# Two-layer graph network with attention and expert feed-forward blocks

A Trainium2 kernel in raw Bass, and a series of changes to it. Each change is traced through the code, then its result is given.

The kernel keeps 1250 node rows in `x_res` as ten tiles of 125 and runs two layers on them. Layer 0 normalises the rows, builds a dense adjacency from one-hot matmuls over edge pairs, applies attention, and sends each row to two of eight experts; layer 1 adds a graph hop, a second attention and one picked expert. The expert stage loops over slots of 128 rows: sync loads `slot_r`, tensor transposes it and multiplies by `w1_sb` and `w2_sb`, scalar applies Gelu into `hid`, vector adds `b2_sb` into `y_sb`, and sync stores it. Expert weights sit in two halves chosen by `e % 2`, and gpsimd reloads a half once expert `e - 2` has finished. Semaphores, most of them counted by slot number, order the expert stage, with slot counts and bases read into registers from `table_i`.

## The inputs

The reference program's inputs, by name, type and shape:

~~~text
x: float32 [1250, 512]
src: int32 [20000]
dst: int32 [20000]
L0_gnn_W_l: float32 [512, 512]
L0_gnn_b_l: float32 [512]
L0_gnn_W_r: float32 [512, 512]
L0_mix_w_qkv: float32 [512, 1536]
L0_mix_w_proj: float32 [512, 512]
L0_mix_b_proj: float32 [512]
L0_ffn_gate_w: float32 [512, 8]
L0_ffn_gate_b: float32 [8]
L0_ffn_w1: float32 [8, 512, 1024]
L0_ffn_b1: float32 [8, 1024]
L0_ffn_w2: float32 [8, 1024, 512]
L0_ffn_b2: float32 [8, 512]
L1_gnn_t_emb: float32 [256]
L1_gnn_W: float32 [512, 512]
L1_gnn_b: float32 [512]
L1_gnn_Wt: float32 [256, 512]
L1_gnn_bt: float32 [512]
L1_mix_W_qkv: float32 [1536, 512]
L1_mix_b_qkv: float32 [1536]
L1_mix_W_out: float32 [512, 512]
L1_mix_b_out: float32 [512]
L1_ffn_Wg: float32 [512, 16]
L1_ffn_bg: float32 [16]
L1_ffn_We: float32 [16, 512, 512]
L1_ffn_be: float32 [16, 512]
~~~

## The kernel

This version passes the check below. Parts that the changes do not touch are left out, as marked.

~~~python
from contextlib import ExitStack
import numpy as np
import concourse.bass as bass
from concourse import mybir
ALU = mybir.AluOpType
ACT = mybir.ActivationFunctionType
AX = mybir.AxisListType
F32 = mybir.dt.float32
F16 = mybir.dt.float16
BF16 = mybir.dt.bfloat16
I32 = mybir.dt.int32
U32 = mybir.dt.uint32
N, D, EDGES = 1250, 512, 20000
P = 128
TP = 125
NT = N // TP
KB = D // P
CHUNKS = [(0, 500), (500, 500), (1000, 250)]
PAIRS = EDGES // (2 * TP)
H, HD = 8, 64
E0, F0, SLOT = 8, 1024, 128
FB = F0 // P
SLOTS = (2 * N - E0) // SLOT + E0 + 1
SLOTS_SURE = 2 * N // SLOT + 1
E1 = 16
EPS_LN, EPS_ATT = 1e-5, 1e-6
GROUP = 10
GW = GROUP * H
GROUPS = N // GROUP
BATCH = 5
BIG = 1000.0
HALF = NT // 2
class Count:
    def __init__(self, sem):
        self.sem, self.n = sem, 0
# ... lines 36 to 39 left out
class Chain:
    def __init__(self, eng, count):
        self.eng, self.count = eng, count
    def __call__(self, ins):
        self.eng.wait_ge(self.count.sem, self.count.add(ins))
def blocks(w):
    return w.rearrange("(b p) n -> p b n", p=P)
def build(nc, t):
    with ExitStack() as top:
        def sb(name, shape, dt=F32, scope=top):
            return scope.enter_context(nc.sbuf_tensor(name, shape, dt))
        def sem(name):
            return top.enter_context(nc.semaphore(name))
        bank = top.enter_context(nc.psum_tensor("bank", [P, 8, 512], F32))
# ... lines 54 to 77 left out
        slots_x = nc.dram_tensor("slots_x", (SLOTS * SLOT, D), F32, kind="Internal").ap()
        slots_y = nc.dram_tensor("slots_y", (SLOTS * SLOT, D), F32, kind="Internal").ap()
# ... lines 80 to 85 left out
        def layernorm(block, which):
            base = which * NT
            @block.vector
            def _(dve):
                chain = Chain(dve, dve_n)
                for i in range(NT):
                    if which == 0:
                        dve.wait_ge(s_x[i // HALF], 16)
                    nc.vector.bn_stats(stats[:, i], x_res[:, i]).then_inc(s_bn, 1)
                    dve.wait_ge(s_bn, base + i + 1)
                    ins = nc.vector.bn_aggr(moments[:, i], stats[:, i])
                    if i % HALF == HALF - 1:
                        chain(ins)
                        tiles = slice(i + 1 - HALF, i + 1)
                        nc.vector.tensor_scalar(rs_var[:, tiles], moments[:, tiles, 1], EPS_LN, None, ALU.add).then_inc(s_var, 1)
                for c in range(2):
                    tiles = slice(c * HALF, (c + 1) * HALF)
                    dve.wait_ge(s_sqrt, 2 * which + c + 1)
                    refine_rsqrt(chain, rstd[:, tiles], rs_var[:, tiles], rs_root[:, tiles], rs_tmp[:, tiles])
                    for i in range(c * HALF, (c + 1) * HALF):
                        nc.vector.tensor_scalar(xn_r[:, i], x_res[:, i], moments[:, i, 0:1], rstd[:, i:i + 1],
                                                ALU.subtract, ALU.mult).then_inc(s_normed, 1)
            @block.tensor
            def _(pe):
                if which == 0:
                    pe.wait_ge(s_const, 16 * N_CONST)
                for i in range(NT):
                    pe.wait_ge(s_normed, base + i + 1)
                    if i >= 2:
                        pe.wait_ge(s_evac, base + i - 1)
                    for b in range(KB):
                        ins = nc.tensor.transpose(bank[:, i % 2, b * P:b * P + TP], xn_r[:, i, b * P:(b + 1) * P],
                                                  ident[0:TP, 0:TP])
                    ins.then_inc(s_turned, 1)
            @block.scalar
            def _(act):
                for c in range(2):
                    tiles = slice(c * HALF, (c + 1) * HALF)
                    act.wait_ge(s_var, 2 * which + c + 1)
                    nc.scalar.activation(rs_root[:, tiles], rs_var[:, tiles], ACT.Sqrt).then_inc(s_sqrt, 1)
                for i in range(NT):
                    act.wait_ge(s_turned, base + i + 1)
                    nc.scalar.copy(xn_c[:, :, i * TP:(i + 1) * TP],
                                   bank[:, i % 2, :].rearrange("p (b n) -> p b n", b=KB)[:, :, 0:TP]).then_inc(s_evac, 1)
        N_CONST = 7
# ... lines 131 to 135 left out
        with ExitStack() as scope:
# ... lines 137 to 149 left out
            s_hot = [sem("onehot_ready_0"), sem("onehot_ready_1")]
            s_used = [sem("onehot_used_0"), sem("onehot_used_1")]
            s_adj = sem("window_copied")
            s_plan, s_edge_f = sem("plan_ready"), sem("edges_as_floats")
            s_span = sem("span_ready")
            s_spanp = sem("span_turned")
            with nc.Block() as block:
# ... lines 157 to 170 left out
                    fill = slots_x[0:SLOTS * SLOT].rearrange("(p a) d -> p (a d)", p=P)
                    width = 4 * D
                    for c in range(SLOTS // 4):
                        sp.dma_start(fill[:, c * width:(c + 1) * width], zeros[:]).then_inc(s_zfill, 16)
                    spare = slots_y[SLOTS_SURE * SLOT:].rearrange("(p a) d -> p (a d)", p=P)
                    for c in range((SLOTS - SLOTS_SURE) // 4):
                        sp.dma_start(spare[:, c * width:(c + 1) * width], zeros[:]).then_inc(s_zfill, 16)
                    sp.wait_ge(s_zfill, 16 * ((2 * SLOTS - SLOTS_SURE) // 4))
                @block.scalar
                def _(act):
                    for c in range(2):
                        act.dma_start(x_res[:, c * HALF:(c + 1) * HALF],
                                      t["x"].rearrange("(t p) d -> p t d", p=TP)[:, c * HALF:(c + 1) * HALF]).then_inc(s_x[c], 16)
                @block.gpsimd
                def _(pool):
                    nc.gpsimd.memset(zeros[:], 0.0).then_inc(s_zero, 1)
            with nc.Block() as block:
                layernorm(block, 0)
            with nc.Block() as block:
                @block.vector
                def _(dve):
                    chain = Chain(dve, dve_n)
                    nc.vector.memset(zeros16[:], 0.0)
                    chain(nc.vector.memset(ones16[:], 1.0))
                    dve.wait_ge(s_edges, 32)
                    nc.vector.tensor_copy(edge_f[:], edge_i[:]).then_inc(s_edge_f, 1)
                    dve.wait_ge(s_edge_f, 1)
                    chain(nc.vector.tensor_reduce(span[:, 0:1], edge_f[:, 1], AX.X, ALU.min))
                    chain(nc.vector.tensor_reduce(span[:, 1:2], edge_f[:, 1], AX.X, ALU.max))
                    for m in range(2):
                        nc.vector.tensor_scalar(span_w[:, m], ones[0:PAIRS, 0:NT], span[:, m:m + 1], None,
                                                ALU.mult).then_inc(s_span, 1)
                    dve.wait_ge(s_spanp, 1)
                    spans = bank[0:NT, 1, :]
                    w_first, w_last = smallc[0:NT, 0:1], smallc[0:NT, 1:2]
                    pair_no = smallc[0:NT, 8:8 + PAIRS]
                    chain(nc.vector.tensor_scalar(fl1[:], spans[:, P:P + PAIRS], w_first, None, ALU.is_ge))
                    chain(nc.vector.scalar_tensor_tensor(fl2[:], spans[:, 0:PAIRS], w_last, fl1[:], ALU.is_le, ALU.mult))
                    chain(nc.vector.scalar_tensor_tensor(key[:], pair_no, -BIG, fl2[:], ALU.add, ALU.mult))
                    chain(nc.vector.tensor_reduce(plan[:, 0:1], key[:], AX.X, ALU.min))
                    chain(nc.vector.scalar_tensor_tensor(key[:], pair_no, 1.0, fl2[:], ALU.add, ALU.mult))
                    chain(nc.vector.tensor_reduce(plan[:, 1:2], key[:], AX.X, ALU.max))
                    chain(nc.vector.tensor_scalar(plan[:, 0:1], plan[:, 0:1], BIG, PAIRS - 1.0, ALU.add, ALU.min))
                    chain(nc.vector.tensor_tensor(plan[:, 2:3], plan[:, 1:2], plan[:, 0:1], ALU.subtract))
                    nc.vector.tensor_scalar(plan[:, 2:3], plan[:, 2:3], 1.0, None, ALU.max).then_inc(s_span, 1)
                    dve.wait_ge(s_spanp, 2)
                    chain(nc.vector.tensor_copy(plan[:, 3:4], bank[0:NT, 2, 0:1]))
                    for m in range(2):
                        chain(nc.vector.tensor_copy(edge_c[:, m, :, 0:PAIRS], bank[0:TP, 0, :].rearrange(
                            "p (m j u) -> p m j u", m=2, j=2)[:, m, :, 0:PAIRS]))
                    nc.vector.tensor_copy(plan_i[:], plan[:]).then_inc(s_plan, 1)
                    dve.wait_ge(s_plan, 1)
                    for w in range(NT):
                        first = dve.value_load(plan_i[w:w + 1, 0:1], min_val=0, max_val=PAIRS - 1)
                        count = dve.value_load(plan_i[w:w + 1, 2:3], min_val=1, max_val=PAIRS)
                        base = dve.value_load(plan_i[w:w + 1, 3:4], min_val=0, max_val=NT * PAIRS)
                        with dve.Fori(0, count) as i:
                            for j in range(2):
                                dve.wait_ge(s_used[j], base + i)
                                nc.vector.tensor_scalar(onehot_dst[:, j], iota[0:TP, w * TP:(w + 1) * TP],
                                                        edge_c[:, 1, j, bass.ds(first + i, 1)], None,
                                                        ALU.is_equal).then_inc(s_hot[j], 1)
                                nc.vector.tensor_scalar(onehot_src[:, j], iota[0:TP, :],
                                                        edge_c[:, 0, j, bass.ds(first + i, 1)], None,
                                                        ALU.is_equal).then_inc(s_hot[j], 1)
                @block.tensor
                def _(pe):
                    pe.wait_ge(s_edge_f, 1)
                    for m in range(2):
                        for j in range(2):
                            nc.tensor.transpose(bank[0:TP, 0, (2 * m + j) * P:(2 * m + j) * P + PAIRS],
                                                edge_f[:, m, j * TP:(j + 1) * TP], ident[0:PAIRS, 0:PAIRS])
                    pe.wait_ge(s_span, 2)
                    for m in range(2):
                        ins = nc.tensor.matmul(bank[0:NT, 1, m * P:m * P + PAIRS], span_w[:, m],
                                               ident[0:PAIRS, 0:PAIRS], start=True, stop=True)
                    ins.then_inc(s_spanp, 1)
                    pe.wait_ge(s_span, 3)
                    nc.tensor.matmul(bank[0:NT, 2, 0:1], before[0:NT, 0:NT], plan[:, 2:3],
                                     start=True, stop=True).then_inc(s_spanp, 1)
                    pe.wait_ge(s_plan, 1)
                    for w in range(NT):
                        count = pe.value_load(plan_i[w:w + 1, 2:3], min_val=1, max_val=PAIRS)
                        base = pe.value_load(plan_i[w:w + 1, 3:4], min_val=0, max_val=NT * PAIRS)
                        bk = 3 * (w % 2) if w else 3 * (w % 2)
                        if w >= 2:
                            pe.wait_ge(s_adj, w - 1)
                        for b in range(3):
                            nc.tensor.matmul(bank[0:TP, bk + b, :], zeros16[0:TP, 0:TP], zeros16[0:TP, :],
                                             start=True, stop=False, skip_group_check=True)
                        with pe.Fori(0, count) as i:
                            for j in range(2):
                                pe.wait_ge(s_hot[j], 2 * (base + i) + 2)
                                nc.tensor.matmul(bank[0:TP, bk + 2, 2 * P - 1:2 * P], onehot_dst[:, j], ones16[0:TP, 0:1],
                                                 start=False, stop=False, skip_group_check=True)
                                for s in range(NT):
                                    ins = nc.tensor.matmul(
                                        bank[0:TP, bk + s // 4, (s % 4) * P:(s % 4) * P + TP],
                                        onehot_src[:, j, s * TP:(s + 1) * TP], onehot_dst[:, j],
                                        start=False, stop=False, skip_group_check=True)
                                ins.then_inc(s_used[j], 1)
                @block.scalar
                def _(act):
                    act.wait_ge(s_plan, 1)
                    for w in range(NT):
                        count = act.value_load(plan_i[w:w + 1, 2:3], min_val=1, max_val=PAIRS)
                        base = act.value_load(plan_i[w:w + 1, 3:4], min_val=0, max_val=NT * PAIRS)
                        bk = 3 * (w % 2)
                        act.wait_ge(s_used[1], base + count)
                        win = bank[0:TP, bk:bk + 3, :].rearrange("p b (r n) -> p (b r) n", n=P)
                        nc.scalar.copy(adj_t[:, :, w * TP:(w + 1) * TP], win[:, 0:NT, 0:TP])
                        nc.scalar.copy(deg[:, w:w + 1], win[:, NT - 1, P - 1:P]).then_inc(s_adj, 1)
        with ExitStack() as scope:
            agg = wqkv0[:, 0:KB * N].rearrange("p (b n) -> p b n", b=KB)
            q_c = sb("q_c", [P, KB, N], scope=scope)
            qtmp = sb("qtmp", [P, 2, 512], scope=scope)
            kv_r = sb("kv_r", [TP, 2, 2 * D], scope=scope)
            ksum = sb("ksum", [P, KB], scope=scope)
            ksum_h = sb("ksum_h", [P, KB, P], scope=scope)
            kv_h = sb("kv_h", [P, KB, P], scope=scope)
            kvw = w_proj
            rdeg = sb("rdeg", [TP, NT], scope=scope)
            s_q, s_kv, s_min, s_exp, s_qf = (sem(n) for n in ("q_ready", "kv_ready", "min_ready", "exp_ready", "q_feature"))
            s_kf, s_vc, s_acc, s_agg, s_aggc, s_z, s_qz = (sem(n) for n in (
                "k_feature", "v_copied", "kv_summed", "agg_ready", "agg_copied", "z_ready", "q_scaled"))
            s_kvh, s_kvw, s_kvwc, s_out, s_outc = (sem(n) for n in ("kv_masked", "kvw_ready", "kvw_copied", "out_ready", "out_used"))
            s_bp = sem("bias_added")
            NQ = KB * len(CHUNKS)
            with nc.Block() as block:
                @block.gpsimd
                def _(pool):
                    pool.wait_ge(s_w0, 96)
                    for i in range(NT):
                        nc.gpsimd.tensor_tensor(x_res[:, i], x_res[:, i], b_proj[:], ALU.add).then_inc(s_bp, 1)
                @block.tensor
                def _(pe):
                    pe.wait_ge(s_w0, 96)
                    n = 0
                    for m in range(KB):
                        for a, w in CHUNKS:
                            if n >= 2:
                                pe.wait_ge(s_qf, n - 1)
                            for b in range(KB):
                                ins = nc.tensor.matmul(bank[:, n % 2, 0:w], wqkv[:, b, m * P:(m + 1) * P], xn_c[:, b, a:a + w],
                                                       start=b == 0, stop=b == KB - 1)
                            ins.then_inc(s_q, 1)
                            n += 1
                    def kv_sums(i):
                        pe.wait_ge(s_kf, i + 1)
                        pe.wait_ge(s_vc, i + 1)
                        k, v = kv_r[:, i % 2, 0:D], kv_r[:, i % 2, D:2 * D]
                        for m in range(KB):
                            nc.tensor.matmul(bank[:, 6, m * P:(m + 1) * P], v[:, m * P:(m + 1) * P], k[:, m * P:(m + 1) * P],
                                             start=i == 0 and m == 0, stop=i == NT - 1, skip_group_check=True)
                        for m in range(KB):
                            ins = nc.tensor.matmul(bank[:, 7, m:m + 1], k[:, m * P:(m + 1) * P], ones[0:TP, 0:1],
                                                   start=i == 0 and m == 0, stop=i == NT - 1, skip_group_check=True)
                        ins.then_inc(s_acc, 1)
                    for i in range(NT):
                        if i >= 2:
                            pe.wait_ge(s_kf, i - 1)
                            pe.wait_ge(s_vc, i - 1)
                        for g in range(2):
                            for b in range(KB):
                                ins = nc.tensor.matmul(bank[0:TP, 2 + 2 * (i % 2) + g, :], xn_c[:, b, i * TP:(i + 1) * TP],
                                                       wqkv[:, b, (1 + g) * D:(2 + g) * D], start=b == 0, stop=b == KB - 1)
                            ins.then_inc(s_kv, 1)
# ... lines 338 to 453 left out
        with ExitStack() as moe:
# ... lines 455 to 462 left out
            s_w = [sem(f"expert_loaded_{e}") for e in range(E0)]
            s_hd, s_gelu, s_yd, s_ye, s_yst, s_xl, s_xt, s_xr = (sem(n) for n in (
                "hidden_ready", "gelu_ready", "y_ready", "y_added", "y_stored", "slot_loaded", "slot_turned", "slot_columns"))
            def load_expert(eng, e):
                q = e % 2
                eng.dma_start(w1_sb[:, q], blocks(t["L0_ffn_w1"][e])).then_inc(s_w[e], 16)
                eng.dma_start(w2_sb[:, q], blocks(t["L0_ffn_w2"][e])).then_inc(s_w[e], 16)
                eng.dma_start(b1_sb[:, q], t["L0_ffn_b1"][e]).then_inc(s_w[e], 16)
                eng.dma_start(b2_sb[:, q], t["L0_ffn_b2"][e].partition_broadcast(P)).then_inc(s_w[e], 16)
            with ExitStack() as scope:
# ... lines 473 to 484 left out
                with nc.Block() as block:
                    @block.sync
                    def _(sp):
                        sp.dma_start(gate_w[:], blocks(t["L0_ffn_gate_w"])).then_inc(s_gate_w, 16)
                        sp.dma_start(gate_b[:], t["L0_ffn_gate_b"].partition_broadcast(TP)).then_inc(s_gate_w, 16)
                        load_expert(sp, 0)
                        load_expert(sp, 1)
                    @block.tensor
                    def _(pe):
                        pe.wait_ge(s_gate_w, 32)
                        for i in range(NT):
                            for b in range(KB):
                                ins = nc.tensor.matmul(bank[0:TP, 0, i * E0:(i + 1) * E0], xn_c[:, b, i * TP:(i + 1) * TP],
                                                       gate_w[:, b], start=b == 0, stop=b == KB - 1)
                        ins.then_inc(s_lg, 1)
                        pe.wait_ge(s_oh, 2)
                        hot = m01[:].rearrange("p t e -> p (t e)")
                        nc.tensor.matmul(bank[0:TP, 1, 0:NT * E0], before[0:TP, 0:TP], hot, start=True, stop=True)
                        nc.tensor.matmul(bank[0:TP, 2, 0:NT * E0], ones[0:TP, 0:TP], hot, start=True, stop=True).then_inc(s_pre, 1)
                    @block.vector
                    def _(dve):
                        chain = Chain(dve, dve_n)
                        V = nc.vector
                        full = [TP, NT, E0]
                        def over_e(a):
                            return a.unsqueeze(2).to_broadcast(full)
# ... lines 511 to 535 left out
                        chain(V.tensor_tensor(choice[:, 0], r1[:], sm[:], ALU.mult))
                        chain(V.tensor_tensor(choice[:, 1], r2[:], sm[:], ALU.mult))
                        chain(V.memset(tot[:, 0], 0.0))
                        dve.wait_ge(s_pre, 1)
                        for i in range(NT):
                            chain(V.tensor_tensor(tot[:, i + 1], tot[:, i], bank[0:TP, 2, i * E0:(i + 1) * E0], ALU.add))
                        steps = smallc[0:TP, 144:144 + NT].unsqueeze(1).to_broadcast([TP, E0, NT])
                        chain(V.tensor_tensor(gt[:], tot[:, NT].unsqueeze(2).to_broadcast([TP, E0, NT]), steps, ALU.is_gt))
                        chain(V.tensor_reduce(tbl[:, 0, 0:E0], gt[:], AX.X, ALU.add))
                        chain(V.tensor_scalar(tbl[:, 0, 0:E0], tbl[:, 0, 0:E0], 1.0, None, ALU.max))
                        chain(V.memset(tbl[:, 1, 0:1], 0.0))
                        chain(V.memset(tbl[:, 0, E0:E0 + 1], 0.0))
                        for e in range(E0):
                            chain(V.tensor_tensor(tbl[:, 1, e + 1:e + 2], tbl[:, 1, e:e + 1], tbl[:, 0, e:e + 1], ALU.add))
                        chain(V.tensor_copy(table_i[:], tbl[0:1]))
                        pre = bank[0:TP, 1, 0:NT * E0].rearrange("p (t e) -> p t e", e=E0)
                        chain(V.tensor_tensor(rank[:], tot[:, 0:NT], pre, ALU.add))
                        chain(V.scalar_tensor_tensor(rank[:], over_t(tbl[:, 1, 0:E0]), float(SLOT), rank[:], ALU.mult, ALU.add))
                        for c, hot in enumerate((oh1, oh2)):
                            chain(V.tensor_tensor(ky[:], hot[:], rank[:], ALU.mult))
                            chain(V.tensor_reduce(place[:, c], ky[:], AX.X, ALU.add))
                        V.tensor_copy(place_i[:], place[:]).then_inc(s_pl, 1)
                    @block.scalar
                    def _(act):
                        act.wait_ge(s_oh, 1)
                        act_n.add(nc.scalar.activation(pr[:], pr[:], ACT.Exp))
                    @block.gpsimd
                    def _(pool):
                        pool.wait_ge(s_pl, 1)
                        for i in range(NT):
                            for c in range(2):
                                pool.indirect_dma_start(
                                    out=slots_x, out_offset=bass.IndirectOffsetOnAxis(ap=place_i[:, c, i:i + 1], axis=0),
                                    in_=xn_r[:, i], in_offset=None).then_inc(s_sc, 16)
                        pool.wait_ge(s_sc, 16 * 2 * NT)
            with ExitStack() as scope:
                s_free, s_stored = sem("expert_buffers_free"), sem("results_stored")
                slot_r = sb("slot_r", [P, D], scope=scope)
                slot_c = sb("slot_c", [P, KB, P], scope=scope)
                hid = sb("hid", [P, FB, P], scope=scope)
                y_sb = sb("y_sb", [P, D], scope=scope)
                hid_p = bank[:, 4:8, 0:P]
                turn_p = bank[:, 2, :].rearrange("p (b n) -> p b n", b=KB)
                y_p = bank[:, 3, :]
                def expert_slots(eng, e):
                    count = eng.value_load(table_i[0:1, 0, e:e + 1], min_val=1, max_val=NT)
                    base = eng.value_load(table_i[0:1, 1, e:e + 1], min_val=0, max_val=SLOTS - 1)
                    return count, base
                def slot_rows(dram, g):
                    if not isinstance(g, int):
                        g = nc.s_assert_within(g, 0, SLOTS - 1, skip_runtime_bounds_check_because=(
                            "the experts' slots number SLOTS - 1 at most, as their sizes sum to 2 N"))
                    return dram.rearrange("(s p) d -> s p d", p=SLOT)[bass.ds(g, 1)].rearrange("a p d -> (a p) d")
                with nc.Block() as block:
                    @block.gpsimd
                    def _(pool):
                        for e in range(2, E0):
                            count, base = expert_slots(pool, e - 2)
                            pool.wait_ge(s_ye, base + count)
                            pool.sem_inc(s_free, 1)
                            pool.wait_ge(s_free, e - 1)
                            load_expert(pool, e)
                    @block.sync
                    def _(sp):
                        sp.dma_start(slot_r[:], slot_rows(slots_x, 0)).then_inc(s_xl, 16)
                        for e in range(E0):
                            count, base = expert_slots(sp, e)
                            with sp.Fori(0, count) as i:
                                g = base + i
                                sp.wait_ge(s_xt, g + 1)
                                sp.dma_start(slot_r[:], slot_rows(slots_x, g + 1)).then_inc(s_xl, 16)
                                sp.wait_ge(s_ye, g + 1)
                                sp.dma_start(slot_rows(slots_y, g), y_sb[:]).then_inc(s_yst, 16)
                        total = sp.value_load(table_i[0:1, 1, E0:E0 + 1], min_val=E0, max_val=SLOTS - 1)
                        sp.wait_ge(s_yst, 16 * total)
                        sp.sem_inc(s_stored, 1)
                        sp.wait_ge(s_stored, 1)
                    @block.tensor
                    def _(pe):
                        def turn(g):
                            pe.wait_ge(s_xl, 16 * (g + 1))
                            for b in range(KB):
                                ins = nc.tensor.transpose(turn_p[:, b], slot_r[:, b * P:(b + 1) * P], ident[:])
                            ins.then_inc(s_xt, 1)
                        turn(0)
                        for e in range(E0):
                            q = e % 2
                            pe.wait_ge(s_w[e], 64)
                            count, base = expert_slots(pe, e)
                            with pe.Fori(0, count) as i:
                                g = base + i
                                pe.wait_ge(s_xr, g + 1)
                                for f in range(FB):
                                    if f >= 4:
                                        pe.wait_ge(s_gelu, g * FB + f - 3)
                                    for b in range(KB):
                                        ins = nc.tensor.matmul(hid_p[:, f % 4], w1_sb[:, q, b, f * P:(f + 1) * P], slot_c[:, b],
                                                               start=b == 0, stop=b == KB - 1)
                                    ins.then_inc(s_hd, 1)
                                turn(g + 1)
                                pe.wait_ge(s_ye, g)
                                for f in range(FB):
                                    pe.wait_ge(s_gelu, g * FB + f + 1)
                                    ins = nc.tensor.matmul(y_p, hid[:, f], w2_sb[:, q, f], start=f == 0, stop=f == FB - 1)
                                ins.then_inc(s_yd, 1)
                    @block.scalar
                    def _(act):
                        for e in range(E0):
                            q = e % 2
                            act.wait_ge(s_w[e], 64)
                            count, base = expert_slots(act, e)
                            with act.Fori(0, count) as i:
                                g = base + i
                                act.wait_ge(s_yd, g)
                                for f in range(FB):
                                    act.wait_ge(s_hd, g * FB + f + 1)
                                    nc.scalar.activation(hid[:, f], hid_p[:, f % 4], ACT.Gelu,
                                                         bias=b1_sb[:, q, f:f + 1]).then_inc(s_gelu, 1)
                    @block.vector
                    def _(dve):
                        dve.wait_ge(s_xt, 1)
                        nc.vector.tensor_copy(slot_c[:], turn_p).then_inc(s_xr, 1)
                        for e in range(E0):
                            q = e % 2
                            dve.wait_ge(s_w[e], 64)
                            count, base = expert_slots(dve, e)
                            with dve.Fori(0, count) as i:
                                g = base + i
                                dve.wait_ge(s_xt, g + 2)
                                nc.vector.tensor_copy(slot_c[:], turn_p).then_inc(s_xr, 1)
                                dve.wait_ge(s_yd, g + 1)
                                dve.wait_ge(s_yst, 16 * g)
                                nc.vector.tensor_tensor(y_sb[:], y_p, b2_sb[:, q], ALU.add).then_inc(s_ye, 1)
            with ExitStack() as scope:
                got = sb("got", [TP, 4, D], scope=scope)
                s_got = [sem(f"gathered_{q}") for q in range(4)]
                s_mix = sem("gathered_used")
                with nc.Block() as block:
                    @block.gpsimd
                    def _(pool):
                        for n in range(2 * NT):
                            i, c = n // 2, n % 2
                            if n >= 4:
                                pool.wait_ge(s_mix, n - 3)
                            pool.indirect_dma_start(
                                out=got[:, n % 4], out_offset=None, in_=slots_y,
                                in_offset=bass.IndirectOffsetOnAxis(ap=place_i[:, c, i:i + 1], axis=0)).then_inc(s_got[n % 4], 16)
                    @block.vector
                    def _(dve):
                        for n in range(2 * NT):
                            i, c = n // 2, n % 2
                            dve.wait_ge(s_got[n % 4], 16 * (n // 4 + 1))
                            nc.vector.scalar_tensor_tensor(x_res[:, i], got[:, n % 4], choice[:, c, i:i + 1], x_res[:, i],
                                                           ALU.mult, ALU.add).then_inc(s_mix, 1)
                            dve.wait_ge(s_mix, n + 1)
        with ExitStack() as layer1:
            qi = sb("qi", [P, H * N], scope=layer1)
            qi_h = qi[:].rearrange("p (h n) -> p h n", h=H)
            wqkv1 = qi[:, 0:KB * 3 * D].rearrange("p (b n) -> p b n", b=KB)
            w_out = sb("w_out", [P, KB, D], scope=layer1)
            bias_c = sb("bias_c", [P, H + KB], scope=layer1)
            s_w1l, s_wg = sem("layer1_mix_weights"), sem("layer1_gnn_weights")
            with ExitStack() as scope:
                w_g = sb("w_g", [P, KB, D], scope=scope)
                w_t = sb("w_t", [P, 2, D], scope=scope)
                t_emb = sb("t_emb", [P, 2], scope=scope)
                t_rep = sb("t_rep", [P, 2, TP], scope=scope)
                bias3 = sb("bias3", [TP, 3, D], scope=scope)
                bias_r = sb("bias_r", [TP, D], scope=scope)
                dinv = sb("dinv", [TP, NT], scope=scope)
                xw = sb("xw", [TP, NT, D], scope=scope)
                utmp = bias3
                s_dinv, s_te, s_xw, s_xwc, s_hop, s_hopc, s_trep, s_b3 = (sem(n) for n in (
                    "dinv_ready", "time_ready", "xw_ready", "xw_copied", "hop_ready", "hop_used", "time_repeated", "bias_summed"))
                with nc.Block() as block:
                    layernorm(block, 2)
                    @block.sync
                    def _(sp):
                        sp.dma_start(w_g[:], blocks(t["L1_gnn_W"])).then_inc(s_wg, 16)
                        sp.dma_start(w_t[:], blocks(t["L1_gnn_Wt"])).then_inc(s_wg, 16)
                        sp.dma_start(t_emb[:], t["L1_gnn_t_emb"]).then_inc(s_wg, 16)
                        for c, name in enumerate(("L1_gnn_b", "L1_gnn_bt", "L1_mix_b_out")):
                            sp.dma_start(bias3[:, c], t[name].partition_broadcast(TP)).then_inc(s_wg, 16)
                        sp.dma_start(wqkv1, blocks(t["L1_mix_W_qkv"])).then_inc(s_w1l, 16)
                        sp.dma_start(w_out[:], blocks(t["L1_mix_W_out"])).then_inc(s_w1l, 16)
                        sp.dma_start(bias_c[:], t["L1_mix_b_qkv"]).then_inc(s_w1l, 16)
                with nc.Block() as block:
                    @block.tensor
                    def _(pe):
                        pe.wait_ge(s_wg, 96)
# ... lines 726 to 745 left out
                    def _(act):
                        act.wait_ge(s_dinv, 1)
                        nc.scalar.activation(rs_root[:], rs_var[:], ACT.Sqrt).then_inc(s_dinv, 1)
                        act.wait_ge(s_dinv, 3)
                        for i in range(NT):
                            act.wait_ge(s_xw, i + 1)
                            nc.scalar.activation(xw[:, i], bank[0:TP, i % 2, :], ACT.Copy, scale=dinv[:, i:i + 1]).then_inc(s_xwc, 1)
# ... lines 753 to 776 left out
            with ExitStack() as scope:
# ... lines 778 to 794 left out
                def banks3(q):
                    return bank[:, 3 * q:3 * q + 3, :].rearrange("p b (r n) -> p (b r) n", n=256)
                def head_chunks(q):
                    return banks3(q)[:, 0:NC5, 0:CW]
                def by5(a):
                    return a.rearrange("p (c n) -> p c n", c=NC5)
                def by_group(a):
                    return a.rearrange("p (g s) -> p g s", s=GROUP)
                with nc.Block() as block:
# ... lines 804 to 849 left out
                    def _(act):
                        for h in range(H):
                            act.wait_ge(s_qk, h + 1)
                            nc.scalar.activation(by5(qk[:, h, 0:N]), head_chunks(h % 2), ACT.Sigmoid, bias=bias_c[:, h:h + 1],
                                                 accum_out=sums[:, h:h + 1]).then_inc(s_qkc, 1)
                        for h in range(H):
                            act.wait_ge(s_hat, h + 1)
                            if h >= 1:
                                act.wait_ge(s_qt, h)
                                act.wait_ge(s_kt, h)
                            nc.scalar.activation(by5(sg[0:HD]), head_chunks(h % 2)[0:HD], ACT.Sigmoid).then_inc(s_sig, 1)
                            act.wait_ge(s_mx, h + 1)
                            nc.scalar.activation(by5(sg[HD:P]), head_chunks(h % 2)[HD:P], ACT.Exp, bias=smx[HD:P, h:h + 1],
                                                 accum_out=sme[HD:P, h:h + 1]).then_inc(s_ex, 1)
                    @block.vector
                    def _(dve):
                        chain = Chain(dve, dve_n)
                        V = nc.vector
# ... lines 868 to 904 left out
                with nc.Block() as block:
                    NB = GROUPS // BATCH
                    def score_bank(q):
                        return bank[0:GW, q, 0:BATCH * GW].rearrange("p (j n) -> p j n", n=GW)
# ... lines 909 to 946 left out
                    def r_in(n, par):
                        return bank[0:HD, 4 + n % 2, 0:BATCH * GW].rearrange("p (j b c s) -> p c b j s", j=BATCH, b=KB, c=2)[:, par]
# ... lines 949 to 952 left out
                    def _(dve):
                        mask4 = tokmask[0:GW, 0:GW].unsqueeze(1).to_broadcast([GW, BATCH, GW])
                        for n in range(NB):
                            dve.wait_ge(s_pm, n + 1)
                            if n >= 2:
                                dve.wait_ge(s_r, n - 1)
                            nc.vector.tensor_tensor(pm_sb[0:GW, n % 2].rearrange("p (j n) -> p j n", n=GW), score_bank(n % 2), mask4,
                                                    ALU.mult).then_inc(s_pmc, 1)
                            nc.vector.tensor_copy(vg_sb[0:GW, n % 2], bank[0:GW, 2 + n % 2, 0:BATCH * HD]).then_inc(s_vgc, 1)
                        for i in range(NT):
                            dve.wait_ge(s_o, i + 1)
                            nc.vector.tensor_tensor(x_res[:, i], x_res[:, i], bank[0:TP, 6 + i % 2, :], ALU.add).then_inc(s_oc, 1)
                        dve.wait_ge(s_oc, NT)
                    @block.scalar
                    def _(act):
                        for n in range(NB):
                            act.wait_ge(s_r, n + 1)
                            nc.scalar.copy(r_out(n, 0), r_in(n, 0))
                            nc.scalar.copy(r_out(n, 1), r_in(n, 1)).then_inc(s_rc, 1)
            with ExitStack() as scope:
# ... lines 973 to 987 left out
                    def _(sp):
                        sp.dma_start(wg[:], blocks(t["L1_ffn_Wg"])).then_inc(s_g1, 16)
                        sp.dma_start(bg[:], t["L1_ffn_bg"].partition_broadcast(TP)).then_inc(s_g1, 16)
                with nc.Block() as block:
                    @block.sync
                    def _(sp):
                        sp.wait_ge(s_pick, 1)
                        e = sp.value_load(pick_i[0:1, 0:1], min_val=0, max_val=E1 - 1)
                        sp.dma_start(w_e[:], t["L1_ffn_We"][bass.ds(e, 1)].rearrange("a (b p) n -> p (a b) n", p=P)).then_inc(s_we, 16)
                        sp.dma_start(b_e[:], t["L1_ffn_be"][bass.ds(e, 1)].rearrange("a n -> (a n)").partition_broadcast(TP)).then_inc(s_we, 16)
                        for i in range(NT):
                            sp.wait_ge(s_yc, i + 1)
                            sp.dma_start(t["out"][i * TP:(i + 1) * TP, :], x_res[:, i]).then_inc(s_st, 16)
                        sp.wait_ge(s_st, 16 * NT)
                    @block.tensor
                    def _(pe):
                        pe.wait_ge(s_mean, 1)
                        pe.wait_ge(s_g1, 32)
                        for b in range(KB):
                            ins = nc.tensor.matmul(bank[0:TP, 0, 0:E1], mean_rep[:, b], wg[:, b], start=b == 0, stop=b == KB - 1)
                        ins.then_inc(s_l1, 1)
                        pe.wait_ge(s_we, 32)
                        for i in range(NT):
                            if i >= 2:
                                pe.wait_ge(s_yc, i - 1)
                            for b in range(KB):
                                ins = nc.tensor.matmul(bank[0:TP, 1 + i % 2, :], xn_c[:, b, i * TP:(i + 1) * TP], w_e[:, b],
                                                       start=b == 0, stop=b == KB - 1)
                            ins.then_inc(s_y, 1)
                    @block.scalar
                    def _(act):
                        act.wait_ge(s_e1, 1)
                        nc.scalar.activation(eg[:], lg[:], ACT.Exp, bias=sc[:, 0:1], accum_out=sc[:, 1:2]).then_inc(s_e1, 1)
                    @block.vector
                    def _(dve):
                        chain = Chain(dve, dve_n)
                        V = nc.vector
# ... lines 1025 to 1066 left out
def kernel(**inputs):
# ... lines 1068 to 1081 left out
    for name, v in a.items():
        v = np.ascontiguousarray(v)
        arrays["in_" + name] = v
        t[name] = nc.dram_tensor("in_" + name, v.shape, mybir.dt.from_np(v.dtype), kind="ExternalInput").ap()
    t["out"] = nc.dram_tensor("out_x", (N, D), F32, kind="ExternalOutput").ap()
# ... lines 1087 to 1090 left out
~~~

## The check

Each version is built for the chip and then run in the instruction-level simulator with its race detector on. The run must end, and the outputs must be finite and agree with the reference within bounds. A version can fail by a data race (a PSUM bank conflict among them), a semaphore race, a deadlock, NaN or inf, wrong values, a read of memory that it has not written, or a refusal by the build. The simulator fills memory that was never written with NaN and refuses most reads of bytes that still belong to an earlier tile.

## Change 1, to the kernel above

~~~diff
--- before.py
+++ after.py
@@ -592,8 +592,6 @@
                         for e in range(2, E0):
                             count, base = expert_slots(pool, e - 2)
                             pool.wait_ge(s_ye, base + count)
-                            pool.sem_inc(s_free, 1)
-                            pool.wait_ge(s_free, e - 1)
                             load_expert(pool, e)
                     @block.sync
                     def _(sp):
~~~

The change removes the `pool.sem_inc(s_free, 1)` and the following `pool.wait_ge(s_free, e - 1)`, so that `load_expert(pool, e)` comes directly after the register-valued wait on `s_ye`. Two things are to be checked: whether the wait for `base + count` on `s_ye` alone orders all reads of `w1_sb`, `w2_sb`, `b1_sb` and `b2_sb` by expert `e - 2` before the new DMAs, and whether the race detector recognises that order.

The add into `y_sb` increments `s_ye` once per slot, so `base + count` means that the add of expert `e - 2`'s last slot, g = base + count - 1, is finished. That add is the last reader of its half of `b2_sb`. It stands behind `dve.wait_ge(s_yd, g + 1)`, so the slot's eight `w2_sb` matmuls are done, and with them all earlier `w1_sb` matmuls, because matmuls complete in program order (the Trainium skill, "TensorE: Matmul & The Clock Gate"). Each of the eight follows `pe.wait_ge(s_gelu, g * FB + f + 1)`, so the reads of `b1_sb` are over too. One count covers all four buffers.

The removed pair was an increment and a wait by gpsimd on itself, so it carried no other engine's event. The remaining threshold comes from registers, but so does `sp.wait_ge(s_ye, g + 1)`, which alone orders the store DMA behind the add that writes `y_sb`. A semaphore wait happens on the issuing sequencer before dispatch (the Trainium skill, "DMA: Bandwidth & Descriptors"), so all four DMAs of `load_expert` are issued after it.

Verdict: it passes the check.

Result: the version passed the check.

## Change 2, to the kernel above

~~~diff
--- before.py
+++ after.py
@@ -226,7 +226,7 @@
                         base = dve.value_load(plan_i[w:w + 1, 3:4], min_val=0, max_val=NT * PAIRS)
                         with dve.Fori(0, count) as i:
                             for j in range(2):
-                                dve.wait_ge(s_used[j], base + i)
+                                dve.wait_ge(s_used[j], base + i + 1)
                                 nc.vector.tensor_scalar(onehot_dst[:, j], iota[0:TP, w * TP:(w + 1) * TP],
                                                         edge_c[:, 1, j, bass.ds(first + i, 1)], None,
                                                         ALU.is_equal).then_inc(s_hot[j], 1)
@@ -235,6 +235,8 @@
                                                         ALU.is_equal).then_inc(s_hot[j], 1)
                 @block.tensor
                 def _(pe):
+                    for j in range(2):
+                        pe.sem_inc(s_used[j], 1)
                     pe.wait_ge(s_edge_f, 1)
                     for m in range(2):
                         for j in range(2):
@@ -276,7 +278,7 @@
                         count = act.value_load(plan_i[w:w + 1, 2:3], min_val=1, max_val=PAIRS)
                         base = act.value_load(plan_i[w:w + 1, 3:4], min_val=0, max_val=NT * PAIRS)
                         bk = 3 * (w % 2)
-                        act.wait_ge(s_used[1], base + count)
+                        act.wait_ge(s_used[1], base + count + 1)
                         win = bank[0:TP, bk:bk + 3, :].rearrange("p b (r n) -> p (b r) n", n=P)
                         nc.scalar.copy(adj_t[:, :, w * TP:(w + 1) * TP], win[:, 0:NT, 0:TP])
                         nc.scalar.copy(deg[:, w:w + 1], win[:, NT - 1, P - 1:P]).then_inc(s_adj, 1)
@@ -591,12 +593,13 @@
                     def _(pool):
                         for e in range(2, E0):
                             count, base = expert_slots(pool, e - 2)
-                            pool.wait_ge(s_ye, base + count)
+                            pool.wait_ge(s_ye, base + count + 1)
                             pool.sem_inc(s_free, 1)
                             pool.wait_ge(s_free, e - 1)
                             load_expert(pool, e)
                     @block.sync
                     def _(sp):
+                        sp.sem_inc(s_yst, 16)
                         sp.dma_start(slot_r[:], slot_rows(slots_x, 0)).then_inc(s_xl, 16)
                         for e in range(E0):
                             count, base = expert_slots(sp, e)
@@ -604,10 +607,10 @@
                                 g = base + i
                                 sp.wait_ge(s_xt, g + 1)
                                 sp.dma_start(slot_r[:], slot_rows(slots_x, g + 1)).then_inc(s_xl, 16)
-                                sp.wait_ge(s_ye, g + 1)
+                                sp.wait_ge(s_ye, g + 2)
                                 sp.dma_start(slot_rows(slots_y, g), y_sb[:]).then_inc(s_yst, 16)
                         total = sp.value_load(table_i[0:1, 1, E0:E0 + 1], min_val=E0, max_val=SLOTS - 1)
-                        sp.wait_ge(s_yst, 16 * total)
+                        sp.wait_ge(s_yst, 16 * total + 16)
                         sp.sem_inc(s_stored, 1)
                         sp.wait_ge(s_stored, 1)
                     @block.tensor
@@ -617,6 +620,7 @@
                             for b in range(KB):
                                 ins = nc.tensor.transpose(turn_p[:, b], slot_r[:, b * P:(b + 1) * P], ident[:])
                             ins.then_inc(s_xt, 1)
+                        pe.sem_inc(s_yd, 1)
                         turn(0)
                         for e in range(E0):
                             q = e % 2
@@ -633,7 +637,7 @@
                                                                start=b == 0, stop=b == KB - 1)
                                     ins.then_inc(s_hd, 1)
                                 turn(g + 1)
-                                pe.wait_ge(s_ye, g)
+                                pe.wait_ge(s_ye, g + 1)
                                 for f in range(FB):
                                     pe.wait_ge(s_gelu, g * FB + f + 1)
                                     ins = nc.tensor.matmul(y_p, hid[:, f], w2_sb[:, q, f], start=f == 0, stop=f == FB - 1)
@@ -646,13 +650,14 @@
                             count, base = expert_slots(act, e)
                             with act.Fori(0, count) as i:
                                 g = base + i
-                                act.wait_ge(s_yd, g)
+                                act.wait_ge(s_yd, g + 1)
                                 for f in range(FB):
                                     act.wait_ge(s_hd, g * FB + f + 1)
                                     nc.scalar.activation(hid[:, f], hid_p[:, f % 4], ACT.Gelu,
                                                          bias=b1_sb[:, q, f:f + 1]).then_inc(s_gelu, 1)
                     @block.vector
                     def _(dve):
+                        dve.sem_inc(s_ye, 1)
                         dve.wait_ge(s_xt, 1)
                         nc.vector.tensor_copy(slot_c[:], turn_p).then_inc(s_xr, 1)
                         for e in range(E0):
@@ -663,8 +668,8 @@
                                 g = base + i
                                 dve.wait_ge(s_xt, g + 2)
                                 nc.vector.tensor_copy(slot_c[:], turn_p).then_inc(s_xr, 1)
-                                dve.wait_ge(s_yd, g + 1)
-                                dve.wait_ge(s_yst, 16 * g)
+                                dve.wait_ge(s_yd, g + 2)
+                                dve.wait_ge(s_yst, 16 * g + 16)
                                 nc.vector.tensor_tensor(y_sb[:], y_p, b2_sb[:, q], ALU.add).then_inc(s_ye, 1)
             with ExitStack() as scope:
                 got = sb("got", [TP, 4, D], scope=scope)
~~~

The change seeds `s_used`, `s_yst`, `s_yd` and `s_ye` with one `sem_inc` each and raises the thresholds of the waits on them by the same amount. Two things are to be checked: whether every wait on these four semaphores still stands for the same event as before, and whether each seed is ordered with the other increments and waits of its semaphore, the DMA increments of `s_yst` included.

With the seeds, `s_used[j]` holds 1 plus the matmul groups done, against `base + i + 1` and `base + count + 1`. `s_yd` holds 1 plus the slots finished in `y_p`, against `g + 1` on scalar and `g + 2` on vector. `s_ye` holds 1 plus the adds, against `g + 1`, `g + 2` and `base + count + 1`. `s_yst` holds 16 plus 16 per store, against `16 * g + 16` and `16 * total + 16`. Subtracting the seed gives the old event at every wait.

The seeds of `s_used` and `s_yd` open the tensor stream of their block, and that of `s_ye` the vector stream; the same engine makes all later increments. At g = 0, and for `s_used` at base + i = 0, the waits for 1 are met by the seed and do not block.

`sp.sem_inc(s_yst, 16)` precedes every store on the sync stream. Store 0 waits for add 0, and add 0 waits for `s_yst` at 16, which only the seed can supply. Add g then waits for store `g - 1`, and store g for add g. One store is in flight at a time, so each further 16 is a complete one.

Verdict: it passes the check.

Result: the version passed the check.

## Change 3, on top of change 2

~~~diff
--- before.py
+++ after.py
@@ -637,7 +637,7 @@
                                                                start=b == 0, stop=b == KB - 1)
                                     ins.then_inc(s_hd, 1)
                                 turn(g + 1)
-                                pe.wait_ge(s_ye, g + 1)
+                                pe.wait_ge(s_ye, g)
                                 for f in range(FB):
                                     pe.wait_ge(s_gelu, g * FB + f + 1)
                                     ins = nc.tensor.matmul(y_p, hid[:, f], w2_sb[:, q, f], start=f == 0, stop=f == FB - 1)
@@ -650,7 +650,7 @@
                             count, base = expert_slots(act, e)
                             with act.Fori(0, count) as i:
                                 g = base + i
-                                act.wait_ge(s_yd, g + 1)
+                                act.wait_ge(s_yd, g)
                                 for f in range(FB):
                                     act.wait_ge(s_hd, g * FB + f + 1)
                                     nc.scalar.activation(hid[:, f], hid_p[:, f % 4], ACT.Gelu,
~~~

The change lowers by one the tensor engine's wait on `s_ye` before the matmuls into `y_p` and the scalar engine's wait on `s_yd` before the activations into `hid`. Two things are to be checked: whether the add into `y_sb` has read `y_p` of slot `g - 1` before it is overwritten, and whether the matmuls of slot `g - 1` have read `hid` before it is overwritten.

With the seed of one, `pe.wait_ge(s_ye, g)` proves only adds 0 to `g - 2`. The matmuls into `y_p` also stand after `turn(g + 1)`, which begins by waiting for 16 * (g + 2) on `s_xl`. That count includes the load of slot `g + 1`, which sync issues in trip g, after trip `g - 1` has passed `sp.wait_ge(s_ye, g + 2)` with the value g + 1: the seed and adds 0 to `g - 1`. Each load after that of slot 0 follows `sp.wait_ge(s_xt, g + 1)`, so loads run one at a time and the 16s are whole. Add `g - 1` has read `y_p` before slot g overwrites it.

`act.wait_ge(s_yd, g)` now proves only the `hid` reads of slots 0 to `g - 2`. Every activation also follows `act.wait_ge(s_hd, g * FB + f + 1)`. The first group behind that count, 8g + 1, is issued on tensor after the eight `y_p` matmuls of slot `g - 1`, and matmuls start and complete in program order. Those eight have finished reading `hid` before the first activation of slot g writes it.

Verdict: it passes the check.

Result: the version passed the check.

## Change 4, on top of change 2

~~~diff
--- before.py
+++ after.py
@@ -593,7 +593,7 @@
                     def _(pool):
                         for e in range(2, E0):
                             count, base = expert_slots(pool, e - 2)
-                            pool.wait_ge(s_ye, base + count + 1)
+                            pool.wait_ge(s_ye, base + count)
                             pool.sem_inc(s_free, 1)
                             pool.wait_ge(s_free, e - 1)
                             load_expert(pool, e)
~~~

The change lowers the gpsimd wait on `s_ye` before `load_expert(pool, e)` from `base + count + 1` to `base + count`, while `s_ye` keeps its seed of one. Two things are to be checked: whether the last add of expert `e - 2` has read `b2_sb` before its half is reloaded, and whether the last matmuls of that expert have read `w2_sb` before its half is reloaded.

`s_ye` starts at 1 from `dve.sem_inc(s_ye, 1)` and gains 1 per add, so `base + count` is reached after base + count - 1 adds. For e = 2 the wait concerns expert 0 with base 0: it passes once slots 0 to count - 2 are added, while slot count - 1 may still be open. That slot's add reads `b2_sb[:, 0]` and nothing places it before the reload. Its eight `w2_sb` matmuls wait on tensor for `s_ye` at g + 1, which is the same count, so they too are not placed before the reload. `s_free` is incremented and awaited by gpsimd alone and adds no order.

The first DMA of `load_expert(pool, 2)` writes `w1_sb[:, 0]`, so that buffer is met before the other two. The add of slot count - 2 covers the tensor stream through that slot's last `y_p` matmul. Next in the stream stand the `w1_sb` matmuls of slot count - 1, behind `pe.wait_ge(s_xr, g + 1)`, and the copy that satisfies it precedes that add on vector. They can read `w1_sb[:, 0]` while the DMA overwrites it with expert 2's weights, a data race that could also harm a chip.

Verdict: it fails with a data race.

Result: the version failed with a data race.

~~~text
RaceCondition: Single-core race (core 0)
WRITE(w1_sb) without proper synchronization with prior op READ(w1_sb) which is PE instruction #2674, but this WRITE is only synchronized with PE instructions through #2673. The current op is SDMA packets on SWDGE queue 0 (qPoolDynamic) engines 0,1,2,3,4,5,6,7,8,9,10,11,12,13,14,15 (#20 on engine 0).
Prior Instruction I-3820 :  PE Matmult wait:S[slot_columns]>=R[PE_tmp_3817] out=[dt.float32@bank_set+2048:[[4096, 128], [1, 128]]] in=[dt.float32@slot_c_set:[[512, 128], [1, 128]], dt.float32@w1_sb_set:[[8192, 128], [1, 128]]] start_tensor_calc=True stop_tensor_calc=False tile_size=(128, 128) tile_position=(0, 0) 
[cut]
~~~

## Change 5, to the kernel above

~~~diff
--- before.py
+++ after.py
@@ -591,7 +591,7 @@
                     def _(pool):
                         for e in range(2, E0):
                             count, base = expert_slots(pool, e - 2)
-                            pool.wait_ge(s_ye, base + count)
+                            pool.wait_ge(s_ye, base + count + 1)
                             pool.sem_inc(s_free, 1)
                             pool.wait_ge(s_free, e - 1)
                             load_expert(pool, e)
~~~

The change raises the gpsimd wait on `s_ye` before `load_expert(pool, e)` from `base + count` to `base + count + 1`, with no seed added to `s_ye`. Two things are to be checked: whether `s_ye` can reach that count using only experts whose weights are loaded before expert `e`, and whether the wait still places all reads of expert `e - 2`'s buffers before the reload.

`tbl[:, 1, e + 1:e + 2]` is `tbl[:, 1, e:e + 1]` plus `tbl[:, 0, e:e + 1]`, so base + count of expert `e - 2` is the base of expert `e - 1`. The new threshold is therefore the add of expert `e - 1`'s first slot. The slot exists, because the counts pass through `ALU.max` with 1.0. Working on it needs `s_w[e - 1]` at 64: expert 1 is loaded by `load_expert(sp, 1)` in an earlier block, and experts 2 to 6 by the preceding trip of this gpsimd loop. The load of slot g + 1 on sync waits for no add after add `g - 1`, so it needs no weights later than those of slot `g - 1`. Trip 2 needs expert 1 and trip 7 needs expert 6, so no circle forms.

Expert e reloads half `e % 2`, the half of expert `e - 2`. Adds run in slot order on vector, so the count includes the add of that expert's last slot, which reads `b2_sb`. It waited on `s_yd` for the `w2_sb` matmuls, which follow the `w1_sb` matmuls and waited on `s_gelu` for the reads of `b1_sb`. The one extra slot reads the other half.

Verdict: it passes the check.

Result: the version passed the check.
